# A change to a kernel

A Trainium2 kernel in raw Bass for eight cores. Each change is traced through the code before it is run; then its result is given, and at the end why.

## The inputs

From the reference program:

~~~python
kernel_name = 'mk_seq_postln_d1_jaxref_1024_cd1a77'
~~~

The reference program's inputs, by name, type and shape, before any split over the cores:

~~~text
L0_attn_x: float32 [16, 2048, 1024]
L0_attn_w_qkv: float32 [1024, 3072]
L0_attn_w_out: float32 [2048, 1024]
L0_attn_alpha: float32 [16]
L0_attn_beta: float32 [16]
L0_ffn_w_gate: int32 [3072, 1024]
L0_ffn_w_up: int32 [3072, 1024]
L0_ffn_w_down: int32 [1024, 3072]
~~~

## The kernel

This version passes the check below. Parts that the changes do not touch are left out, as marked.

~~~python
import numpy as np
import ml_dtypes
from contextlib import ExitStack
import concourse.bass as bass
import concourse.mybir as mybir
from concourse.bass_utils import run_bass_kernel_spmd
F32 = mybir.dt.float32
BF16 = mybir.dt.bfloat16
I32 = mybir.dt.int32
AF = mybir.ActivationFunctionType
OP = mybir.AluOpType
NCORE = 8
SEQ = 2
T = 2048
DM = 1024
NH = 16
ST = 512
NST = T // ST
NCH = ST // 128
NJ = DM // 128
NU = 3072 // 128
NCK = NU // 2
NPR = NJ // 2
NSG = SEQ * NST
NR = 14
NR0 = 8
NHELD = 3
W_STEPS = 2 * NJ
N_STEPS = NU
NSTEP = NSG * W_STEPS + (NSG - 1) * N_STEPS
S127_2 = float(np.float32(1.0) / (np.float32(127.0) * np.float32(127.0)))
INV_EPS = 1.0e6
CV = {
# ... lines 34 to 40 left out
PE_PRO = ("k0 q0 v0 k1 den0.0 den0.1 q1 v1 tx0 tx1 tx2 tx3 k2 hk0 den1.0 den1.1 "
# ... lines 42 to 45 left out
PE_CY = ("k0 w0 v0 w1 q0 n0.0 den0.0 n0.1 den0.1 k1 n1.0 n1.1 v1 q1 "
# ... lines 47 to 49 left out
ACT_PRO = ("ek0 eq0 ek1 rc0.0 rc0.1 eq1 ex0 ex1 ex2 ex3 ek2 rc1.0 rc1.1 xk0 "
# ... lines 51 to 55 left out
ACT_CY = ("ek0 sqa0 eq0 sqa1 rc0.0 rc0.1 ek1 sqb0 eq1 sqb1 "
# ... lines 57 to 59 left out
DVE_PRO = ("kphi0 sk0.0 sk0.1 qphi0 dr0.0 dr0.1 kv0 sv0.0 sv0.1 stc0 nu0.0 "
# ... lines 61 to 73 left out
DVE_CY = ("kphi0 sk0.0 sk0.1 z0.0 z0.1 z0.2 z0.3 kv0 sv0.0 sv0.1 z1.0 z1.1 "
# ... lines 75 to 82 left out
PE_END = ("w0 w1 n0.0 n0.1 n1.0 n1.1 g0 g1 g2 g3 g4 g5 g6 g7 g8 g9 g10 g11 "
          "g12 g13 g14 g15 g16 g17 g18 g19 g20 g21 g22 g23 f0 f1 f2 f3")
ACT_END = ("sqa0 sqa1 s0 s1 sqb0 s2 sqb1 s3 s4 s5 s6 s7 s8 s9 s10 s11 s12 s13 "
           "s14 s15 s16 s17 s18 s19 s20 s21 s22 s23 fsq0 fsq1 fsq2 fsq3")
DVE_END = ("z0.0 z0.1 z0.2 z0.3 z1.0 z1.1 nma0 z1.2 z1.3 nma1 y0 y1 r0.0 r0.1 "
# ... lines 88 to 91 left out
FROM_NEXT = ("k", "v", "q", "den", "ek", "eq", "rc", "kphi", "sk", "kv", "sv",
             "qphi", "dr", "stc", "nu", "of", "wp", "tx",
             "ex")
HELD = ("hk", "hv", "hq", "xk", "xv", "xq")
W_PARTS = {"wa": range(0, 4), "wb": range(4, 6), "wc": range(6, NJ)}
FROM_LAST = ("n", "r", "nmb", "sqb", "o")
def steps(pro, first, cyc, end):
    for cy in range(-1, NSG):
        order = pro if cy < 0 else first if cy == 0 else cyc
        for tok in (order if cy + 1 < NSG else end).split():
            kind = tok.rstrip("0123456789.")
            nums = tok[len(kind):].split(".")
            sg = cy
            if kind in FROM_NEXT:
                sg = cy + 1
            elif kind in FROM_LAST:
                sg = cy - 1
            elif kind in HELD:
                sg = 1
            if 0 <= sg < NSG:
                yield kind, sg, int(nums[0]), int(nums[-1])
def w_step(sg, h2, j):
    return (0 if sg == 0 else W_STEPS + 40 * (sg - 1)) + h2 * NJ + j
def n_step(sg, h2, m):
    return W_STEPS + 40 * sg + (W_STEPS if sg + 1 < NSG else 0) + h2 * NCK + m
def ring_source(n):
    if n < W_STEPS:
        return "w", 0, n // NJ, n % NJ
    sg, r = divmod(n - W_STEPS, 40)
    if sg + 1 < NSG:
        if r < W_STEPS:
            return "w", sg + 1, r // NJ, r % NJ
        r -= W_STEPS
    return "n", sg, r // NCK, r % NCK
def g_last(m):
    return 0
def u_last(m):
    return 0
def d_last(i):
    return 1 if i % 3 == 2 else 0
def gu_cast(kind, M):
    last = g_last if kind == "g" else u_last
    return M // NCK <= last(M % NCK)
def gu_stored(kind, M):
    last = g_last if kind == "g" else u_last
    return M // NCK == last(M % NCK)
def is_cast(n):
    kind, sg, h2, i = ring_source(n)
    return sg == 0 if kind == "w" else sg <= d_last(h2 * NCK + i)
def is_stored(n):
    kind, sg, h2, i = ring_source(n)
    return sg == (0 if kind == "w" else d_last(h2 * NCK + i))
def ring_slot(n):
    return n % NR0 if n < W_STEPS else (n - W_STEPS) % NR
def ring_last(n):
    if n < W_STEPS + NR0:
        return n - NR0
    return n - NR if n >= W_STEPS + NR else -1
def ring_next(n):
    return n + NR0 if n < W_STEPS else n + NR
def ring_loads(n):
    return 16 * sum(is_cast(k) == is_cast(n) and ring_slot(k) == ring_slot(n)
                    for k in range(n + 1))
def held(idx):
    return NPR <= idx < NPR + NHELD
def held_no(t, a):
    return 3 * a + "kvq".index(t)
def live(idx):
    return idx - min(max(idx - NPR, 0), NHELD)
def early(M):
    return 3 <= M < 6
def early_no(kind, M):
    return M - 3 + (3 if kind == "u" else 0)
def gu_before(M):
    return M - 6 if 6 <= M < 9 else M - 3
def gu_loads(kind, M):
    return 16 * sum(gu_cast(kind, k) == gu_cast(kind, M) and not early(k)
                    for k in range(M % 3, M + 1, 3))
def gu_stores(kind, M):
    return 16 * sum(gu_stored(kind, k) and not early(k)
                    for k in range(M % 3, M + 1, 3))
def ring_stores(n):
    return 16 * sum(is_stored(k) and ring_slot(k) == ring_slot(n)
                    for k in range(n + 1))
def build_nc():
    nc = bass.Bass("TRN2", target_bir_lowering=False,
                   dynamic_dma_scratch_size=8192)
    x_in = nc.dram_tensor("x", [SEQ, T, DM], F32, kind="ExternalInput").ap()
    wq_in = nc.dram_tensor("wq", [12, 128, 2048], F32,
                           kind="ExternalInput").ap()
    wo_in = nc.dram_tensor("wo", [W_STEPS, 128, 1024], F32,
                           kind="ExternalInput").ap()
    wg_in = nc.dram_tensor("wg", [NCK, 128, 2048], I32,
                           kind="ExternalInput").ap()
    wu_in = nc.dram_tensor("wu", [NCK, 128, 2048], I32,
                           kind="ExternalInput").ap()
    wd_in = nc.dram_tensor("wd", [N_STEPS, 128, 1024], I32,
                           kind="ExternalInput").ap()
    ab_in = nc.dram_tensor("ab", [1, 2 * NH], F32, kind="ExternalInput").ap()
    cv_in = nc.dram_tensor("cv", [128, 8], F32, kind="ExternalInput").ap()
    ident_in = nc.dram_tensor("ident", [128, 128], BF16,
                              kind="ExternalInput").ap()
    bones_in = nc.dram_tensor("bones", [128, 128], BF16,
                              kind="ExternalInput").ap()
    ones1_in = nc.dram_tensor("ones1", [1, 128], F32, kind="ExternalInput").ap()
    out_d = nc.dram_tensor("out", [SEQ, T, DM], F32, kind="ExternalOutput").ap()
    wq_s = nc.dram_tensor("wq_s", [12, 128, 2048], BF16, kind="Internal").ap()
    wg_s = nc.dram_tensor("wg_s", [NCK, 128, 2048], BF16, kind="Internal").ap()
    wu_s = nc.dram_tensor("wu_s", [NCK, 128, 2048], BF16, kind="Internal").ap()
    wo_s = nc.dram_tensor("wo_s", [W_STEPS, 128, 1024], BF16,
                          kind="Internal").ap()
    wd_s = nc.dram_tensor("wd_s", [N_STEPS, 128, 1024], BF16,
# ... lines 204 to 206 left out
    def sb(name, cols, dt, parts=128):
        return e(nc.sbuf_tensor(name, [parts, cols], dt))
# ... lines 209 to 216 left out
    states_sb = sb("states_sb", 32, F32)
    wq_buf = sb("wq_buf", 3 * 2048, BF16)
    wg_buf = sb("wg_buf", 3 * 2048, BF16)
    wu_buf = sb("wu_buf", 3 * 2048, BF16)
    ring = sb("ring", NR * 1024, BF16)
    xT = sb("xT", NJ * ST, BF16)
    work = sb("work", NCH * DM, F32)
    ebuf = sb("ebuf", 1024, F32)
    kphi = sb("kphi", 1024, F32)
    kvb = sb("kvb", 1024, F32)
    qb = [sb(f"qb{i}", 1024, F32) for i in range(2)]
    runs = sb("runs", 8 * ST, F32)
    denr = [sb(f"denr{i}", 1024, BF16) for i in range(2)]
    denc = [sb(f"denc{i}", 1024, F32) for i in range(2)]
    concat = sb("concat", 2 * NJ * ST, BF16)
    y1T = sb("y1T", NJ * ST, BF16)
    xy = [sb(f"xy{i}", NCH * DM, BF16) for i in range(3)]
    sgb = [sb(f"sgb{i}", ST, BF16) for i in range(4)]
    hbuf = sb("hbuf", NU * ST, BF16)
    junk = sb("junk", DM, BF16)
    stat = sb("stat", 48, F32)
    for name, (idx, val) in CV.items():
        nc.const_aps.register(F32, val, cv_sb[:, idx:idx + 1])
    A_ps = e(nc.psum_tensor("A_ps", [128, 1024], F32))
    B_ps = e(nc.psum_tensor("B_ps", [128, 1024], F32))
    C_ps = e(nc.psum_tensor("C_ps", [128, 1024], F32))
    D_ps = e(nc.psum_tensor("D_ps", [128, 1024], F32))
    def bank(c):
        return (C_ps, D_ps)[c // 2][:, (c % 2) * 512:(c % 2) * 512 + 512]
    def w_bank(sg, h2, c):
        if sg == NSG - 1 and h2 == 1:
            return f_bank(c // 2, c % 2)
        return bank(c)
    def n_bank(sg, h2, c):
        return w_bank(sg + 1, h2, c)
    def f_bank(c, h2):
        return (A_ps, B_ps, C_ps, D_ps)[c][:, h2 * 512:h2 * 512 + 512]
    def f_tile(i):
        if i < 14:
            return ring[:, i * 1024:i * 1024 + 1024]
        if i < 22:
            return runs[:, (i - 14) * 512:(i - 14) * 512 + 512].bitcast(BF16)
        return ebuf[:, (i - 22) * 512:(i - 22) * 512 + 512].bitcast(BF16)
    def ring_at(n):
        return ring[:, ring_slot(n) * 1024:ring_slot(n) * 1024 + 1024]
    def wq_home(idx, t):
        if idx == 2:
            return ring[:, NR0 * 1024 + t * 2048:NR0 * 1024 + (t + 1) * 2048]
        buf = wg_buf if idx == 0 else wu_buf if idx == 1 else wq_buf
        return buf[:, t * 2048:(t + 1) * 2048]
    def held_at(t, a):
        if a == 2:
            return wq_home(2, "kqv".index(t)).bitcast(F32)
        o = "kvq".index(t) * 2048 + a * 6144
        return hbuf[:, o:o + 2048].bitcast(F32)
    def gu_home(kind, M):
        if not early(M):
            buf = wg_buf if kind == "g" else wu_buf
            return buf[:, M % 3 * 2048:M % 3 * 2048 + 2048]
        if kind == "u" and M > 3:
            o = 6144 + (0 if M == 4 else 4096)
            return hbuf[:, o:o + 2048]
        o = (0, 4096, 6144)[M - 3] if kind == "g" else 2048
        return ring[:, o:o + 2048]
    def held_bank(n):
        if n >= 6:
            return B_ps if n == 8 else A_ps
        return (C_ps, D_ps)[n % 2]
    def t_bank(c):
        return bank(c).bitcast(BF16).rearrange("p (j t) -> p j t", j=NJ)
    def t_cols(dst, c):
        return dst.ap().rearrange("p (j t) -> p j t", j=NJ)[
            :, :, c * 128:(c + 1) * 128]
    def sem(name):
        return e(nc.semaphore(name))
    s_const = sem("s_const")
    s_x0 = [sem(f"s_x0{i}") for i in range(NCH)]
    s_xbf = [sem(f"s_xbf{i}") for i in range(NSG)]
    s_xt = sem("s_xt")
    s_yt = sem("s_yt")
    s_wq = [sem(f"s_wq{i}") for i in range(3)]
    s_wg = [sem(f"s_wg{i}") for i in range(3)]
    s_wu = [sem(f"s_wu{i}") for i in range(3)]
    s_ring = [sem(f"s_ring{i}") for i in range(NR)]
    c_wq = [sem(f"c_wq{i}") for i in range(12)]
    c_wg = [sem(f"c_wg{i}") for i in range(3)]
    c_wu = [sem(f"c_wu{i}") for i in range(3)]
    c_ring = [sem(f"c_ring{i}") for i in range(NR)]
    s_out = sem("s_out")
    s_wdl = sem("s_wdl")
    s_fin = sem("s_fin")
    st_wq = [sem(f"st_wq{i}") for i in range(12)]
    st_wg = [sem(f"st_wg{i}") for i in range(3)]
    st_wu = [sem(f"st_wu{i}") for i in range(3)]
    st_ring = [sem(f"st_ring{i}") for i in range(NR)]
    p_bc = sem("p_bc")
    p_tx = sem("p_tx")
    p_ty = sem("p_ty")
    p_k = sem("p_k")
    p_v = sem("p_v")
    p_q = sem("p_q")
    p_den = sem("p_den")
    p_held = sem("p_held")
    p_ring = sem("p_ring")
    p_g = sem("p_g")
    p_u = sem("p_u")
    p_f = sem("p_f")
    a_ex = sem("a_ex")
    a_held = sem("a_held")
    a_ey = sem("a_ey")
    a_dec = sem("a_dec")
    a_k = sem("a_k")
    a_q = sem("a_q")
    a_ln = sem("a_ln")
    a_rc = sem("a_rc")
    a_sil = sem("a_sil")
    a_sq = sem("a_sq")
    a_lnv = sem("a_lnv")
    a_rsta = sem("a_rsta")
    a_rstb = sem("a_rstb")
    v_ex = sem("v_ex")
    v_dec = sem("v_dec")
    v_dc = sem("v_dc")
    v_kphi = sem("v_kphi")
    v_kv = sem("v_kv")
    v_q = sem("v_q")
    v_scan = sem("v_scan")
    v_st = sem("v_st")
    v_dr = sem("v_dr")
    v_nu = sem("v_nu")
    v_of = sem("v_of")
    v_z = sem("v_z")
    v_add = sem("v_add")
    v_nma = sem("v_nma")
    v_nmb = sem("v_nmb")
    v_y1 = sem("v_y1")
    v_h = sem("v_h")
    v_r2 = sem("v_r2")
    v_o = sem("v_o")
    def cvap(name, parts=128):
        return cv_sb[0:parts, CV[name][0]:CV[name][0] + 1]
    def ring_landed(eng, n):
        eng.wait_ge((c_ring if is_cast(n) else s_ring)[ring_slot(n)], ring_loads(n))
    def gu_landed(eng, kind, M):
        if early(M):
            eng.wait_ge(c_wq[early_no(kind, M)], 32)
            return
        if kind == "g":
            done = c_wg if gu_cast(kind, M) else s_wg
        else:
            done = c_wu if gu_cast(kind, M) else s_wu
        eng.wait_ge(done[M % 3], gu_loads(kind, M))
    def wq_landed(eng, idx, t):
        if idx < NPR:
            eng.wait_ge(c_wq[3 * idx + t], 16)
        elif idx < 2 * NPR:
            eng.wait_ge(c_wq[9 + t], 16)
        else:
            eng.wait_ge(s_wq[t], 16 * (idx - 2 * NPR + 1))
    def wq_stored(eng, i):
        eng.wait_ge(st_wq[i], 16)
    def gu_kept(eng, kind, m):
        M = (g_last(m) if kind == "g" else u_last(m)) * NCK + m
        if early(M):
            eng.wait_ge(st_wq[early_no(kind, M)], 32)
            return
        eng.wait_ge((st_wg if kind == "g" else st_wu)[m % 3],
                    gu_stores(kind, M))
    def ring_stored(eng, n):
        if is_stored(n):
            eng.wait_ge(st_ring[ring_slot(n)], ring_stores(n))
    def wo_kept(eng, i):
        ring_stored(eng, w_step(0, i // NJ, i % NJ))
    def wd_kept(eng, i):
        ring_stored(eng, n_step(d_last(i), i // NCK, i % NCK))
    def x_t(sg):
        return xT if sg else y1T
    def two(ap):
        return ap.rearrange("p (o t) -> p o t", o=2)
    def q_twice(a, jj):
        return qb[a % 2][:, jj * 512:(jj + 1) * 512].rearrange(
            "p (o t) -> p o t", o=1).broadcast_to([128, 2, 512])
    def ks_runs(jj):
        return runs[:, jj * 2048 + 1024:jj * 2048 + 2048]
    def kv_runs(jj):
        return runs[:, jj * 2048:jj * 2048 + 1024]
    block = e(nc.Block())
    @block.sync
    def _(s):
        for dst, src in ((cv_sb, cv_in), (bones_sb, bones_in),
                         (ident_sb, ident_in), (ones1_sb, ones1_in), (ab_sb, ab_in)):
            s.dma_start(out=dst[:], in_=src).then_inc(s_const, 16)
        def store_wq(i):
            wq_landed(s, i // 3, i % 3)
            s.dma_start(out=wq_s[i], in_=wq_home(i // 3, i % 3)).then_inc(
                st_wq[i], 16)
        def store_ring(n):
            if n < NSTEP and is_stored(n):
                kind, sg, h2, i = ring_source(n)
                ring_landed(s, n)
                s.dma_start(
                    out=wo_s[h2 * NJ + i] if kind == "w" else wd_s[h2 * NCK + i],
                    in_=ring_at(n)).then_inc(st_ring[ring_slot(n)], 16)
        def x_transpose(sg):
            s.wait_ge(s_xbf[sg], 64)
            s.wait_ge(p_q, live(4 * sg))
            for c in range(NCH):
                s.dma_start(
                    out=t_cols(xT, c),
                    in_=xy[sg % 3][:, c * DM:(c + 1) * DM].rearrange(
                        "p (j f) -> p j f", j=NJ),
                    transpose=True).then_inc(s_xt, 16)
        def y1_transpose(sg):
            for c in range(NCH):
                s.wait_ge(v_y1, sg * 4 + c + 1)
                s.wait_ge(p_u, NU * sg)
                s.dma_start(
                    out=t_cols(y1T, c),
                    in_=xy[sg % 3][:, c * DM:(c + 1) * DM].rearrange(
                        "p (j f) -> p j f", j=NJ),
                    transpose=True).then_inc(s_yt, 16)
        def load_wq(idx, t):
            i = 3 * (idx % NPR) + t
            wq_stored(s, i)
            if idx == 2 * NPR:
                wq_stored(s, 9 + t)
            s.wait_ge((p_k, p_q, p_v)[t], live(idx))
            s.dma_start(out=wq_buf[:, t * 2048:(t + 1) * 2048],
                        in_=wq_s[i]).then_inc(s_wq[t], 16)
        def load_gu(M):
            sg, m = divmod(M, NCK)
            slot = M % 3
            for kind, buf, src, used, done in (
                    ("g", wg_buf, wg_s, p_g, s_wg),
                    ("u", wu_buf, wu_s, p_u, s_wu)):
                if gu_cast(kind, M):
                    continue
                gu_kept(s, kind, m)
                if gu_stored(kind, M - 3):
                    gu_kept(s, kind, (M - 3) % NCK)
                s.wait_ge(used, 2 * (M - 2))
                s.dma_start(out=buf[:, slot * 2048:(slot + 1) * 2048],
                            in_=src[m]).then_inc(done[slot], 16)
        def store_gu(kind, M):
            if M >= NSG * NCK or not gu_stored(kind, M):
                return
            st = (st_wg if kind == "g" else st_wu)[M % 3]
            if early(M):
                st = st_wq[early_no(kind, M)]
            gu_landed(s, kind, M)
            s.dma_start(out=(wg_s if kind == "g" else wu_s)[M % NCK],
                        in_=gu_home(kind, M)).then_inc(st, 16)
        def load_ring(n):
            if n >= NSTEP or is_cast(n):
                return
            kind, sg, h2, i = ring_source(n)
            i += h2 * (NJ if kind == "w" else NCK)
            if kind == "w":
                wo_kept(s, i)
            else:
                wd_kept(s, i)
            if ring_last(n) >= 0:
                s.wait_ge(p_ring, ring_last(n) + 1)
                ring_stored(s, ring_last(n))
            else:
                s.wait_ge(v_kv, NPR + NHELD)
                s.wait_ge(a_q, NPR + NHELD)
            if W_STEPS <= n < W_STEPS + NR0:
                kind2, M = (("g", 3), ("u", 3), ("g", 4), ("g", 5))[
                    (n - W_STEPS) // 2]
                s.wait_ge(p_g if kind2 == "g" else p_u, 2 * M + 2)
                gu_kept(s, kind2, M)
            s.dma_start(out=ring_at(n), in_=(wo_s if kind == "w" else wd_s)[i]
                        ).then_inc(s_ring[ring_slot(n)], 16)
        def load_f(i):
            if i == 0:
                s.wait_ge(p_ring, NSTEP)
            elif i == 14:
                s.wait_ge(v_of, 2 * NPR * NSG)
            elif i == 22:
                s.wait_ge(v_q, NPR * NSG)
            wd_kept(s, i)
            s.dma_start(out=f_tile(i), in_=wd_s[i]).then_inc(s_wdl, 16)
        def store_last(c):
            r0 = (NST - 1) * ST + c * 128
            s.wait_ge(v_o, 4 * (NSG - 1) + c + 1)
            s.dma_start(out=out_d[SEQ - 1, r0:r0 + 128, :],
                        in_=work[:, c * DM:(c + 1) * DM]).then_inc(s_fin, 16)
        for i in range(12):
            store_wq(i)
        for n in range(NR0):
            store_ring(n)
        for M in (0, 2, 1):
            store_gu("g", M)
        for M in (0, 2, 1):
            store_gu("u", M)
        for kind, sg, a, b in steps("", PE_C0, PE_CY, PE_END):
            if kind in ("k", "v", "q"):
                idx = sg * NPR + a
                if idx + 1 < NPR * NSG:
                    load_wq(idx + 1, "kqv".index(kind))
                if kind == "q" and a == NPR - 1 and sg + 1 < NSG:
                    x_transpose(sg + 1)
            elif kind == "hk":
                for n in range(NR0, NR0 + 4):
                    store_ring(n)
            elif kind == "hv":
                for n in range(NR0 + 4, 2 * NR0):
                    store_ring(n)
            elif kind == "w" and sg:
                for j in range(NJ):
                    store_ring(w_step(sg, a, j) + 6)
                    load_ring(ring_next(w_step(sg, a, j)))
            elif kind == "n":
                for m in range(6 * b, 6 * b + 6):
                    store_ring(n_step(sg, a, m) + 6)
                    load_ring(ring_next(n_step(sg, a, m)))
                if a == 0 and b == 0 and sg + 1 < NSG:
                    y1_transpose(sg + 1)
            elif kind == "g" and a % 2 == 1:
                m = a // 2
                if sg == 0 and m == 0:
                    store_gu("u", 4)
                    store_gu("g", 3)
                    store_gu("u", 3)
                elif sg == 0 and m == 1:
                    store_gu("g", 4)
                    store_gu("g", 5)
                    store_gu("u", 5)
                elif sg == 0 and (m < 5 or 8 <= m < 11):
                    store_gu("g", m + (4 if m < 5 else 1))
                    store_gu("u", m + (4 if m < 5 else 1))
                if sg == 0 and m == 6:
                    for n in range(W_STEPS, W_STEPS + NR):
                        load_ring(n)
                M = sg * NCK + m + 3
                if M < NSG * NCK:
                    load_gu(M)
                if sg == NSG - 1 and a < 16:
                    for i in range(3):
                        load_f(m * 3 + i)
            elif kind == "f":
                store_last(a)
        s.wait_ge(s_fin, 64)
    @block.gpsimd
    def _(g):
        def cast_x(sg):
            sq, st = divmod(sg, NST)
            if sg >= 3:
                g.wait_ge(v_r2, 8 * (sg - 2))
            for c in range(NCH):
                r0 = st * ST + c * 128
                g.dma_start(out=xy[sg % 3][:, c * DM:(c + 1) * DM],
                            in_=x_in[sq, r0:r0 + 128, :]).then_inc(
                                s_xbf[sg], 16)
        def cast_x0():
            for c in range(NCH):
                g.dma_start(out=xy[0][:, c * DM:(c + 1) * DM],
                            in_=x_in[0, c * 128:c * 128 + 128, :]).then_inc(
                                s_x0[c], 16)
        def cast_wq(i):
            g.dma_start(out=wq_home(i // 3, i % 3),
                        in_=wq_in[i]).then_inc(c_wq[i], 16)
        def cast_gu(kind, M):
            if M >= NSG * NCK or not gu_cast(kind, M):
                return
            slot = M % 3
            buf, src, used, done = ((wg_buf, wg_in, p_g, c_wg) if kind == "g"
                                    else (wu_buf, wu_in, p_u, c_wu))
            if M >= 3:
                g.wait_ge(used, 2 * (gu_before(M) + 1))
                if gu_stored(kind, gu_before(M)):
                    gu_kept(g, kind, gu_before(M) % NCK)
            else:
                a = 0 if kind == "g" else 1
                g.wait_ge((p_k, p_q, p_v)[M], a + 1)
                g.wait_ge(p_held, held_no("kqv"[M], a) + 1)
                wq_stored(g, 3 * a + M)
            g.dma_start(out=buf[:, slot * 2048:(slot + 1) * 2048],
                        in_=src[M % NCK]).then_inc(done[slot], 16)
        def cast_early(kind, M):
            if kind == "u" and M == 4:
                g.wait_ge(a_k, NPR + 2)
            elif kind == "u" and M == 5:
                g.wait_ge(a_q, NPR + 2)
            else:
                n = NJ + (2 if kind == "u" else (0, 4, 6)[M - 3])
                g.wait_ge(p_ring, n + 2)
                ring_stored(g, n)
                ring_stored(g, n + 1)
            g.dma_start(out=gu_home(kind, M),
                        in_=(wg_in if kind == "g" else wu_in)[M]).then_inc(
                            c_wq[early_no(kind, M)], 16)
        def cast_ring(n):
            if n >= NSTEP or not is_cast(n):
                return
            kind, sg, h2, i = ring_source(n)
            if ring_last(n) >= 0:
                g.wait_ge(p_ring, ring_last(n) + 1)
                ring_stored(g, ring_last(n))
            src = wo_in[h2 * NJ + i] if kind == "w" else wd_in[h2 * NCK + i]
            g.dma_start(out=ring_at(n), in_=src).then_inc(
                c_ring[ring_slot(n)], 16)
        def store_out(sg):
            sq, st = divmod(sg, NST)
            for c in range(NCH):
                r0 = st * ST + c * 128
                g.wait_ge(v_o, 4 * sg + c + 1)
                g.dma_start(out=out_d[sq, r0:r0 + 128, :],
                            in_=work[:, c * DM:(c + 1) * DM]).then_inc(
                                s_out, 16)
        cast_x0()
        for i in range(6):
            cast_wq(i)
        cast_x(1)
        for i in range(6, 12):
            cast_wq(i)
        for n in range(NR0):
            cast_ring(n)
        for M in (0, 2, 1):
            cast_gu("g", M)
        for M in (0, 2, 1):
            cast_gu("u", M)
        for n in range(NR0, NR0 + 6):
            cast_ring(n)
        for kind, sg, a, b in steps("", PE_C0, PE_CY, PE_END):
            if kind == "w":
                for j in range(6 if sg == 0 and a == 0 else 0, NJ):
                    cast_ring(ring_next(w_step(sg, a, j)))
                if sg == 0:
                    for early_kind, M in (("g", 3), ("u", 4), ("u", 3),
                                          ("g", 4), ("g", 5), ("u", 5)):
                        cast_early(early_kind, M)
                    cast_x(2)
            elif kind == "n":
                for m in range(6 * b, 6 * b + 6):
                    cast_ring(ring_next(n_step(sg, a, m)))
            elif kind == "g" and a % 2 == 1:
                m = a // 2
                M = sg * NCK + m + (6 if sg == 0 and m < 3 else 3)
                if sg or not 3 <= m < 6:
                    cast_gu("g", M)
                    cast_gu("u", M)
                if sg and a == 3:
                    store_out(sg - 1)
                    if sg + 2 < NSG:
                        cast_x(sg + 2)
        g.wait_ge(s_out, 64 * (NSG - 1))
    @block.tensor
    def _(t):
        t.wait_ge(v_dec, 1)
        t.wait_ge(s_const, 80)
        t.matmul(A_ps[:, 0:2 * NH], ones1_sb[:], dtmp_sb[:], start=True,
                 stop=True).then_inc(p_bc, 1)
        def qkv_group(sg, wts, ps):
            for sub in range(2):
                woff = sub * 1024
                for ki in range(NJ):
                    m = t.matmul(
                        ps[:, sub * 512:sub * 512 + 512],
                        wts[:, woff + ki * 128:woff + (ki + 1) * 128],
                        x_t(sg)[:, ki * ST:(ki + 1) * ST],
                        start=(ki == 0), stop=(ki == NJ - 1))
            return m
        def transposes(src, c, done):
            for j in range(NJ):
                m = t.transpose(t_bank(c)[:, j, :],
                                src[:, c * DM + j * 128:c * DM + j * 128 + 128],
                                ident_sb[:])
            m.then_inc(done, 1)
        def unit(kind, U, ps):
            wbuf = gu_home(kind, U // 2)
            woff = U % 2 * 1024
            for ki in range(NJ):
                m = t.matmul(
                    ps[:, U % 2 * 512:U % 2 * 512 + 512],
                    wbuf[:, woff + ki * 128:woff + (ki + 1) * 128],
                    y1T[:, ki * ST:(ki + 1) * ST],
                    start=(ki == 0), stop=(ki == NJ - 1))
            return m
        for c in range(NCH):
            t.wait_ge(s_x0[c], 16)
            transposes(xy[0], c, p_tx)
        n_kv = n_den = 0
        for kind, sg, a, b in steps(PE_PRO, PE_C0, PE_CY, PE_END):
            idx = sg * NPR + a
            if kind == "k":
                if a == 0 and sg == 0:
                    t.wait_ge(v_ex, NCH)
                elif a == 0:
                    t.wait_ge(s_xt, 64 * (sg - 1))
                if idx == 0:
                    t.wait_ge(v_dc, 1)
                elif idx == NPR + NHELD:
                    t.wait_ge(a_held, 3 * NHELD - 1)
                else:
                    t.wait_ge(a_q, idx)
                wq_landed(t, idx, 0)
                qkv_group(sg, wq_home(idx, 0), A_ps).then_inc(p_k, 1)
            elif kind == "v":
                if n_kv:
                    t.wait_ge(v_kv, n_kv)
                if n_den:
                    t.wait_ge(a_ln, n_den)
                wq_landed(t, idx, 2)
                qkv_group(sg, wq_home(idx, 2), B_ps).then_inc(p_v, 1)
                n_kv = idx + 1
            elif kind == "q":
                t.wait_ge(a_k, idx + 1)
                wq_landed(t, idx, 1)
                qkv_group(sg, wq_home(idx, 1), A_ps).then_inc(p_q, 1)
            elif kind in ("hk", "hv", "hq"):
                n = held_no(kind[1], a)
                if n < 2:
                    t.wait_ge(a_ex, NCH)
                elif n < 6:
                    t.wait_ge(a_held, n - 1)
                elif n == 6:
                    t.wait_ge(a_q, NPR)
                elif n == 7:
                    t.wait_ge(a_held, 7)
                else:
                    t.wait_ge(v_kv, n_kv)
                    t.wait_ge(a_ln, n_den)
                wq_landed(t, a, "kqv".index(kind[1]))
                qkv_group(sg, wq_home(a, "kqv".index(kind[1])),
                          held_bank(n)).then_inc(p_held, 1)
            elif kind == "den":
                t.wait_ge(v_dr, 2 * idx + b + 1)
                t.wait_ge(v_kv, n_kv)
                if n_den:
                    t.wait_ge(a_ln, n_den)
                if idx == NPR + 1 and b == 0:
                    t.wait_ge(a_held, 3 * NHELD)
                for dec in range(2):
# ... lines 752 to 765 left out
            elif kind in ("w", "wp") or kind in W_PARTS:
# ... lines 767 to 771 left out
                for j in js:
# ... lines 773 to 776 left out
                    for dec in range(2):
                        kt = dec * NJ + j
                        for c in range(NCH):
                            if j == 0 and dec == 0:
                                if h2 == 1 and sg == NSG - 1:
                                    t.wait_ge(a_q, NPR * NSG)
                                    t.wait_ge(a_ln, 2 * NPR * NSG)
                                elif h2 == 1:
                                    t.wait_ge(v_z, 8 * sg + c + 1)
# ... lines 786 to 793 left out
                                concat[:, kt * ST + c * 128:
                                       kt * ST + (c + 1) * 128],
                                ring_at(n)[:, dec * 512:dec * 512 + 512],
                                start=(j == 0 and dec == 0),
                                stop=(j == NJ - 1 and dec == 1))
                    m.then_inc(p_ring, 1)
            elif kind == "n":
                for k in range(6 * b, 6 * b + 6):
                    n = n_step(sg, a, k)
                    ring_landed(t, n)
                    for half in range(2):
                        kt = 2 * k + half
                        for c in range(NCH):
                            if kt == 0:
                                if sg == NSG - 2:
                                    t.wait_ge(
                                        v_z, 8 * (sg + 1) + 4 * a + c + 1)
                                elif a == 1:
                                    t.wait_ge(v_r2, 8 * sg + c + 1)
                                else:
                                    t.wait_ge(v_z, 8 * (sg + 1) + 4 + c + 1)
                            m = t.matmul(
                                n_bank(sg, a, c),
                                hbuf[:, kt * ST + c * 128:
                                     kt * ST + (c + 1) * 128],
                                ring_at(n)[:, half * 512:half * 512 + 512],
                                start=(kt == 0), stop=(kt == NU - 1))
                    m.then_inc(p_ring, 1)
            elif kind == "g":
                U = sg * NU + a
                M = U // 2
                if a == 0 and sg == 0:
                    t.wait_ge(a_ey, NCH)
                elif a == 0:
                    t.wait_ge(s_yt, 64 * sg)
                r_done = 8 * (sg - 1) + (4 if sg + 1 < NSG else 0) + a + 1
                if a >= 2:
                    t.wait_ge(a_sil, U - 1)
                elif sg:
                    t.wait_ge(v_r2, r_done)
                gu_landed(t, "g", M)
                unit("g", U, C_ps).then_inc(p_g, 1)
                if a >= 2:
                    t.wait_ge(v_h, U - 1)
                elif sg:
                    t.wait_ge(v_r2, r_done + 2)
                gu_landed(t, "u", M)
                unit("u", U, D_ps).then_inc(p_u, 1)
            elif kind == "f":
                if a == 0:
                    t.wait_ge(s_wdl, 16 * N_STEPS)
                if a < 2:
                    t.wait_ge(v_r2, 8 * (NSG - 2) + 4 + 2 * a + 2)
                elif a == 2:
                    t.wait_ge(a_sil, NU * NSG)
                for h2 in range(2):
                    for kt in range(NU):
                        if a == 0 and h2 == 0:
                            t.wait_ge(v_h, NU * sg + kt + 1)
                        m = t.matmul(
                            f_bank(a, h2),
                            hbuf[:, kt * ST + a * 128:kt * ST + a * 128 + 128],
                            f_tile(h2 * NCK + kt // 2)[
                                :, kt % 2 * 512:kt % 2 * 512 + 512],
                            start=(kt == 0), stop=(kt == NU - 1))
                    m.then_inc(p_f, 1)
    @block.scalar
    def _(s):
        s.wait_ge(s_const, 80)
        s.activation(dtmp_sb[:], ab_sb[:], AF.Sigmoid).then_inc(a_dec, 1)
        s.wait_ge(a_dec, 1)
        s.activation(dtmp_sb[:], dtmp_sb[:], AF.Relu,
                     bias=cvap("neg_eps8", 1)).then_inc(a_dec, 1)
        s.activation(ebuf[0:1, 0:2 * NH], ab_sb[:], AF.Exp).then_inc(a_dec, 1)
        n_sq = n_lnv = 0
        for kind, sg, a, b in steps(ACT_PRO, ACT_C0, ACT_CY, ACT_END):
            idx = sg * NPR + a
            n = 2 * idx + b
            if kind == "ex":
                s.wait_ge(p_tx, NCH + a + 1)
                s.activation(t_cols(xT, a), t_bank(a), AF.Copy).then_inc(
                    a_ex, 1)
            elif kind == "ey" and sg == 0:
                s.wait_ge(p_ty, a + 1)
                s.activation(t_cols(y1T, a), t_bank(a), AF.Copy).then_inc(
                    a_ey, 1)
            elif kind in ("xk", "xv", "xq"):
                n = held_no(kind[1], a)
                s.wait_ge(p_held, n + 1)
                if n >= 6:
                    wq_stored(s, 6 + "kqv".index(kind[1]))
                s.activation(held_at(kind[1], a), held_bank(n)[:],
                             AF.Copy).then_inc(a_held, 1)
            elif kind == "ek":
                if held(idx):
                    s.wait_ge(a_held, held_no("k", a) + 1)
                else:
                    s.wait_ge(p_k, live(idx) + 1)
                k_from = held_at("k", a) if held(idx) else A_ps[:]
                if idx:
                    s.wait_ge(v_q, idx)
                else:
                    s.wait_ge(a_dec, 3)
                s.activation(ebuf[:], k_from, AF.Exp)
                if idx:
                    s.wait_ge(v_kv, idx)
                s.activation(kphi[:], k_from, AF.Relu).then_inc(a_k, 1)
            elif kind == "eq":
                if held(idx):
                    s.wait_ge(a_held, held_no("q", a) + 1)
                else:
                    s.wait_ge(p_q, live(idx) + 1)
                q_from = held_at("q", a) if held(idx) else A_ps[:]
                s.wait_ge(v_kphi, idx + 1)
                s.activation(ebuf[:], q_from, AF.Exp)
                if idx > 1:
                    s.wait_ge(v_nu, 2 * (idx - 1))
                s.activation(qb[a % 2][:], q_from, AF.Relu).then_inc(a_q, 1)
            elif kind == "rc":
                s.wait_ge(p_den, n + 1)
                if n > 1:
                    s.wait_ge(v_of, n - 1)
                s.activation(denc[b][:], B_ps[:], AF.Ln,
                             bias=cvap("tiny")).then_inc(a_ln, 1)
                s.wait_ge(a_ln, n + 1)
                s.activation(denc[b][:], denc[b][:], AF.Exp,
                             scale=-1.0).then_inc(a_rc, 1)
            elif kind in ("sqa", "sqb"):
                so = 0 if kind == "sqa" else 24
                if kind == "sqa":
                    s.wait_ge(v_nma, 2 * sg + a + 1)
                else:
                    s.wait_ge(v_nmb, 2 * sg + a + 1)
                for c in (2 * a, 2 * a + 1):
                    if n_sq:
                        s.wait_ge(a_sq, n_sq)
                    s.activation(
                        junk[:], work[:, c * DM:(c + 1) * DM],
                        AF.Square, bias=stat[:, so + 8 + c:so + 9 + c],
                        accum_out=stat[:, so + 12 + c:so + 13 + c]
                    ).then_inc(a_sq, 1)
                    n_sq += 1
                s.wait_ge(a_sq, n_sq)
                rs = stat[:, so + 16 + 2 * a:so + 18 + 2 * a]
                s.activation(rs, stat[:, so + 12 + 2 * a:so + 14 + 2 * a],
                             AF.Ln, bias=cvap("eps_ln"),
                             scale=cvap("inv_dm")).then_inc(a_lnv, 1)
                n_lnv += 1
                s.wait_ge(a_lnv, n_lnv)
                s.activation(rs, rs, AF.Exp, scale=cvap("neghalf")).then_inc(
                    a_rsta if kind == "sqa" else a_rstb, 1)
            elif kind == "fsq":
                s.wait_ge(v_nmb, 2 * sg + a + 1)
                s.wait_ge(a_sq, n_sq)
                s.activation(
                    junk[:], work[:, a * DM:(a + 1) * DM], AF.Square,
                    bias=stat[:, 32 + a:33 + a],
                    accum_out=stat[:, 36 + a:37 + a]).then_inc(a_sq, 1)
                n_sq += 1
                s.wait_ge(a_sq, n_sq)
                rs = stat[:, 40 + a:41 + a]
                s.activation(rs, stat[:, 36 + a:37 + a], AF.Ln,
                             bias=cvap("eps_ln"),
                             scale=cvap("inv_dm")).then_inc(a_lnv, 1)
                n_lnv += 1
                s.wait_ge(a_lnv, n_lnv)
                s.activation(rs, rs, AF.Exp, scale=cvap("neghalf")).then_inc(
                    a_rstb, 1)
            elif kind == "s":
                U = sg * NU + a
                s.wait_ge(p_g, U + 1)
                if U >= 4:
                    s.wait_ge(v_h, U - 3)
                s.activation(sgb[U % 4][:],
                             C_ps[:, U % 2 * 512:U % 2 * 512 + 512], AF.Silu,
                             scale=cvap("inv127")).then_inc(a_sil, 1)
    @block.vector
    def _(v):
        v.wait_ge(a_dec, 2)
        v.tensor_scalar(dtmp_sb[:], dtmp_sb[:], 1e-8, None,
# ... lines 974 to 988 left out
        def scans(sg, a, jj, src, dst, kd):
            j = 2 * a + jj
            for dec in range(2):
                sidx = j * 4 + kd * 2 + dec
                v.tensor_tensor_scan(
                    dst[:, dec * 512:(dec + 1) * 512],
                    dcols_sb[:, dec * 8 + j:dec * 8 + j + 1]
                    .broadcast_to([128, 512]),
                    src[:, jj * 512:(jj + 1) * 512],
                    0.0 if sg % NST == 0 else states_sb[:, sidx:sidx + 1],
                    OP.mult, OP.add).then_inc(v_scan, 1)
        n_add = 0
        for kind, sg, a, b in steps(DVE_PRO, DVE_C0, DVE_CY, DVE_END):
            idx = sg * NPR + a
            n = 2 * idx + b
            if kind == "kphi":
# ... lines 1005 to 1013 left out
            elif kind == "kv":
# ... lines 1015 to 1017 left out
                else:
                    v.wait_ge(p_v, live(idx) + 1)
                v.tensor_tensor(kvb[:], kphi[:],
                                held_at("v", a) if held(idx) else B_ps[:],
# ... lines 1022 to 1094 left out
            elif kind == "h":
                U = sg * NU + a
# ... lines 1097 to 1158 left out
def _prep_weights(w_qkv, w_out, w_gate, w_up, w_down):
    def tile_kmaj(w, t):
        return (w[:, t * 128:(t + 1) * 128].reshape(NJ, 128, 128)
                .transpose(1, 0, 2).reshape(128, NJ * 128))
    wq = np.empty((12, 128, 2048), dtype=np.float32)
    for pr in range(NPR):
        for t, first in enumerate((8, 0, 16)):
            for sub in range(2):
# ... lines 1167 to 1204 left out
    for name, (idx, val) in CV.items():
# ... lines 1206 to 1220 left out
def kernel(L0_attn_x, L0_attn_w_qkv, L0_attn_w_out, L0_attn_alpha,
           L0_attn_beta, L0_ffn_w_gate, L0_ffn_w_up, L0_ffn_w_down):
    in_maps = make_inputs(L0_attn_x, L0_attn_w_qkv, L0_attn_w_out,
                          L0_attn_alpha, L0_attn_beta, L0_ffn_w_gate,
                          L0_ffn_w_up, L0_ffn_w_down)
    nc = build_nc()
    res = run_bass_kernel_spmd(nc, in_maps, core_ids=list(range(NCORE)))
    out = np.concatenate(
        [np.asarray(r["out"], dtype=np.float32) for r in res.results], axis=0)
    return out.reshape(16, T, DM)
~~~

## The check

Each version is built for the chip and then run in the instruction-level simulator with its race detector on. The run must end, and the outputs must be finite and agree with the reference within bounds. A version can fail by a data race, a semaphore race, a deadlock, NaN or inf, wrong values, a read of memory that it has not written, or a refusal by the build. The simulator fills memory that was never written with NaN and refuses most reads of bytes that still belong to an earlier tile.

## Change 1, to the kernel above

~~~diff
--- before.py
+++ after.py
@@ -305,7 +305,8 @@
     s_out = sem("s_out")
     s_wdl = sem("s_wdl")
     s_fin = sem("s_fin")
-    st_wq = [sem(f"st_wq{i}") for i in range(12)]
+    st_wq = [sem(f"st_wq{i}") for i in range(6)]
+    st_wqt = [sem(f"st_wqt{i}") for i in range(3)]
     st_wg = [sem(f"st_wg{i}") for i in range(3)]
     st_wu = [sem(f"st_wu{i}") for i in range(3)]
     st_ring = [sem(f"st_ring{i}") for i in range(NR)]
@@ -371,14 +372,16 @@
             eng.wait_ge(c_wq[3 * idx + t], 16)
         elif idx < 2 * NPR:
             eng.wait_ge(c_wq[9 + t], 16)
+        elif idx < 3 * NPR:
+            eng.wait_ge(c_wq[9 + t], 16 * (idx - 2 * NPR + 2))
         else:
-            eng.wait_ge(s_wq[t], 16 * (idx - 2 * NPR + 1))
+            eng.wait_ge(s_wq[t], 16 * (idx - 3 * NPR + 1))
     def wq_stored(eng, i):
-        eng.wait_ge(st_wq[i], 16)
+        eng.wait_ge(st_wqt[i % 3], 16 * (i // 3 + 1))
     def gu_kept(eng, kind, m):
         M = (g_last(m) if kind == "g" else u_last(m)) * NCK + m
         if early(M):
-            eng.wait_ge(st_wq[early_no(kind, M)], 32)
+            eng.wait_ge(st_wq[early_no(kind, M)], 16)
             return
         eng.wait_ge((st_wg if kind == "g" else st_wu)[m % 3],
                     gu_stores(kind, M))
@@ -407,9 +410,10 @@
                          (ident_sb, ident_in), (ones1_sb, ones1_in), (ab_sb, ab_in)):
             s.dma_start(out=dst[:], in_=src).then_inc(s_const, 16)
         def store_wq(i):
-            wq_landed(s, i // 3, i % 3)
-            s.dma_start(out=wq_s[i], in_=wq_home(i // 3, i % 3)).then_inc(
-                st_wq[i], 16)
+            wq_landed(s, 2 * NPR + i // 3, i % 3)
+            s.dma_start(out=wq_s[i],
+                        in_=wq_home(2 * NPR + i // 3, i % 3)).then_inc(
+                            st_wqt[i % 3], 16)
         def store_ring(n):
             if n < NSTEP and is_stored(n):
                 kind, sg, h2, i = ring_source(n)
@@ -437,8 +441,10 @@
                     transpose=True).then_inc(s_yt, 16)
         def load_wq(idx, t):
             i = 3 * (idx % NPR) + t
+            if idx < 3 * NPR:
+                return
             wq_stored(s, i)
-            if idx == 2 * NPR:
+            if idx == 3 * NPR:
                 wq_stored(s, 9 + t)
             s.wait_ge((p_k, p_q, p_v)[t], live(idx))
             s.dma_start(out=wq_buf[:, t * 2048:(t + 1) * 2048],
@@ -502,8 +508,6 @@
             s.wait_ge(v_o, 4 * (NSG - 1) + c + 1)
             s.dma_start(out=out_d[SEQ - 1, r0:r0 + 128, :],
                         in_=work[:, c * DM:(c + 1) * DM]).then_inc(s_fin, 16)
-        for i in range(12):
-            store_wq(i)
         for n in range(NR0):
             store_ring(n)
         for M in (0, 2, 1):
@@ -515,6 +519,8 @@
                 idx = sg * NPR + a
                 if idx + 1 < NPR * NSG:
                     load_wq(idx + 1, "kqv".index(kind))
+                if 2 * NPR <= idx + 1 < 3 * NPR:
+                    store_wq(3 * (idx + 1 - 2 * NPR) + "kqv".index(kind))
                 if kind == "q" and a == NPR - 1 and sg + 1 < NSG:
                     x_transpose(sg + 1)
             elif kind == "hk":
@@ -591,7 +597,6 @@
                 a = 0 if kind == "g" else 1
                 g.wait_ge((p_k, p_q, p_v)[M], a + 1)
                 g.wait_ge(p_held, held_no("kqv"[M], a) + 1)
-                wq_stored(g, 3 * a + M)
             g.dma_start(out=buf[:, slot * 2048:(slot + 1) * 2048],
                         in_=src[M % NCK]).then_inc(done[slot], 16)
         def cast_early(kind, M):
@@ -640,7 +645,17 @@
         for n in range(NR0, NR0 + 6):
             cast_ring(n)
         for kind, sg, a, b in steps("", PE_C0, PE_CY, PE_END):
-            if kind == "w":
+            if kind in ("k", "v", "q"):
+                idx = sg * NPR + a + 1
+                if 2 * NPR <= idx < 3 * NPR:
+                    t = "kqv".index(kind)
+                    g.wait_ge((p_k, p_q, p_v)[t], live(idx))
+                    if idx > 2 * NPR:
+                        wq_stored(g, 3 * (idx - 1 - 2 * NPR) + t)
+                    g.dma_start(out=wq_buf[:, t * 2048:(t + 1) * 2048],
+                                in_=wq_in[3 * (idx - 2 * NPR) + t]).then_inc(
+                                    c_wq[9 + t], 16)
+            elif kind == "w":
                 for j in range(6 if sg == 0 and a == 0 else 0, NJ):
                     cast_ring(ring_next(w_step(sg, a, j)))
                 if sg == 0:
@@ -880,8 +895,6 @@
             elif kind in ("xk", "xv", "xq"):
                 n = held_no(kind[1], a)
                 s.wait_ge(p_held, n + 1)
-                if n >= 6:
-                    wq_stored(s, 6 + "kqv".index(kind[1]))
                 s.activation(held_at(kind[1], a), held_bank(n)[:],
                              AF.Copy).then_inc(a_held, 1)
             elif kind == "ek":
~~~

### Trace

1. The diff hunk by hunk.
   - `st_wq` shrinks from 12 to 6, and `st_wqt[3]` is new.
   - `wq_landed` gains a branch for idx 8..11 on `c_wq[9 + t]`, and `s_wq` counts from idx 12.
   - `wq_stored` counts on `st_wqt`.
   - `gu_kept` waits for 16 on early tiles.
   - `store_wq` reads `wq_buf` for idx 8..11.
   - `load_wq` returns below idx 12, and its extra wait moves to idx 12.
   - The 12 stores at the head of sync go, and stores appear in its loop.
   - `cast_gu` loses a `wq_stored`.
   - gpsimd casts `wq_in` again into `wq_buf` in its loop.
   - The scalar `xk/xv/xq` copies lose a `wq_stored` for n >= 6.

2. Semaphore arrays. Early tiles use `early_no`: g gives 0..2 and u gives 3..5, so six entries suffice. Formerly each had a wq store and a gu store, hence 32. Now only `store_gu` increments them, and `gu_kept` asks 16. `c_wq[0..5]` still receive two casts, so the 32 in `gu_landed` holds. Three fewer semaphores are allocated.

3. Can the second increment on `c_wq[0..5]` disturb a wait for 16, now that sync's wait on it is gone? The remaining waiters are PE's idx 0, 1 and the held groups a = 0, 1. Before `cast_early`, the gpsimd queue passes `cast_gu` M = 0, 2, 1 for both kinds, each with `g.wait_ge(p_held, held_no("kqv"[M], a) + 1)` and the p_k/p_q/p_v wait. All six tiles are covered, so every such wait is past.

4. Removed WAR waits. The `wq_stored` in `cast_gu` protected a store's read of `wg_buf`/`wu_buf`; no store reads them now. The PE reads are covered by the two waits above. The scalar one protected slots 8..13 of `ring`, home of idx 2: the copy for k, a = 2 writes `wq_home(2, 0)`, the tile that the held k matmul read. `s.wait_ge(p_held, n + 1)` follows that matmul, and the Trainium skill's TensorE page states that matmuls complete in program order, so the earlier sg 0 reader is done too, provided the group order follows the sequence begun in `PE_PRO` (k2 precedes hk0).

5. First trip of the new cast. sync and gpsimd iterate with an empty prologue, so the first k/v/q is in `PE_C0` with sg = 1. Pairs 4..6 are held, leaving idx 7. gpsimd computes idx = 8 and waits p_k >= `live(8)` = 5: four groups of sg 0 plus group 7. That group was the last reader of tile 9 in `wq_buf`. For t = 1, 2 the tuple `(p_k, p_q, p_v)[t]` agrees with "kqv". The cast raises `c_wq[9]` from 16 to 32, and `wq_landed(8)` asks 16*(0+2) = 32.

6. Middle and last trips. For idx 9 gpsimd waits p_k >= 6 and `wq_stored(g, 0 + t)`, which is `st_wqt[t]` >= 16: the store of idx 8 has finished reading. Then `c_wq[9]` becomes 48, as asked. At idx 11 the wait is `st_wqt` >= 48 and the cast makes 80; 16*(3+2) = 80. Store 9 + t makes 64.

7. Could one increment satisfy another's wait? Cast idx n+1 waits for store n, which waits for cast n, so `c_wq[9 + t]` and `st_wqt[t]` never have two DMAs in flight. The skill's DMA page warns of two flights sharing a semaphore; this chain prevents it.

8. Loads. `load_wq(12, t)` waits `st_wqt` >= 16 for its source and, by `if idx == 3 * NPR`, >= 64, so idx 11's store has read `wq_buf`. `live(12)` = 9 counts group 11. `s_wq` becomes 16, and `wq_landed(12)` asks 16. Idx 13 asks 32 and 32 comes. The last, idx 31, asks 320, the twentieth load. `wq_s` is never read before its store. `wq_home` for idx >= 3 gives `wq_buf`, so stores, casts and matmuls share one address.

9. Legality. The cast from F32 to BF16 is issued by gpsimd, where the skill's DMA page puts casts. The store is a plain BF16 copy on sync.

10. Does sync deadlock at its new store? At position k it waits for gpsimd's cast at the same position, which waits for PE at that position and an earlier sync store. In `PE_C0`, gpsimd may sit in `cast_early` on `ring_stored(g, n)` for n up to 15. sync stores 12..15 at `hv`. PE's idx 7 waits a_held >= 3*NHELD - 1 = 8, so all held v groups lie before k3, and those stores precede sync's k3. `p_ring` >= 16 needs only the attention output steps on PE; the transpose of sg 2 and later loads behind sync's k3 are not needed for them. No cycle.

11. If `w0` lay after k3, gpsimd would wait for PE's k3 first, while sync stands at `hv` for cast 14. PE does not need 14 before its own `w` groups, so it proceeds.

12. Cycle sg = 1. gpsimd's ring casts wait `ring_stored(n)`, which sync issues six steps earlier, so the coupling stays forward. At g, a = 3, gpsimd also waits `v_o` in `store_out(0)`. If k2 lies after g3 in `PE_CY`, the cast of idx 11 and sync's store now wait behind output 0. A cycle would need DVE's `o` of sg 0 to stand after work of pair 3 or late `h` units. The rest of `PE_CY` and `DVE_CY` is left out. What is printed: n1.1 stands before v1 in `PE_CY`; `sqb1` follows `eq1` in `ACT_CY`; g0..g3 of sg 1 wait `v_r2`. So the inputs of `o` come early, and nothing printed puts `o` late.

13. Weighing. Counts, buffer reuse and sources all agree at first, middle and last trip. The riskiest new access is the gpsimd overwrite of `wq_buf`; `g.wait_ge((p_k, p_q, p_v)[t], live(idx))` with `wq_stored(g, 3 * (idx - 1 - 2 * NPR) + t)` closes it. A residual doubt is a stall cycle through `store_out` in the unprinted order. The forecast is that the version passes.

Verdict before the run: it passes the check (chance of passing: 83 in 100).

### Result

The version passed the check. It also gave the right result on a Trainium2 chip.

## Why change 1 passed

A near version failed with a semaphore race:

~~~text
SemaphoreRace: SP (I-127) waits for semaphore $173 st_wq0 >= 16, which can be met by SP (I-96) (incremented it to 16) and also by SP (I-100) (incremented it to 32): on hardware the wait may pass after either.
~~~

From that version to this one:

~~~diff
--- before.py
+++ after.py
@@ -306,5 +306,6 @@
     s_wdl = sem("s_wdl")
     s_fin = sem("s_fin")
-    st_wq = [sem(f"st_wq{i}") for i in range(12)]
+    st_wq = [sem(f"st_wq{i}") for i in range(6)]
+    st_wqt = [sem(f"st_wqt{i}") for i in range(3)]
     st_wg = [sem(f"st_wg{i}") for i in range(3)]
     st_wu = [sem(f"st_wu{i}") for i in range(3)]
@@ -377,5 +378,5 @@
             eng.wait_ge(s_wq[t], 16 * (idx - 3 * NPR + 1))
     def wq_stored(eng, i):
-        eng.wait_ge(st_wq[i], 32 if i < 6 else 16)
+        eng.wait_ge(st_wqt[i % 3], 16 * (i // 3 + 1))
     def gu_kept(eng, kind, m):
         M = (g_last(m) if kind == "g" else u_last(m)) * NCK + m
@@ -413,5 +414,5 @@
             s.dma_start(out=wq_s[i],
                         in_=wq_home(2 * NPR + i // 3, i % 3)).then_inc(
-                            st_wq[i], 16)
+                            st_wqt[i % 3], 16)
         def store_ring(n):
             if n < NSTEP and is_stored(n):
~~~

It holds because no awaited count on `st_wq` or `st_wqt` can be met by either of two unordered stores.

The change delays the twelve `wq` stores into the loop, the first three of them into the same cycle as the early gate and up stores. The near version counted both kinds on `st_wq[i]`, with `gu_kept` asking 16 and `wq_stored` asking 32 for i < 6. Its message says that an SP wait for `st_wq0` >= 16 (I-127) could be met by I-96 or by I-100, both on SP. In that version only `store_gu("g", 3)` and `store_wq(0)` raise `st_wq[0]`, and only `gu_kept` asks it for 16; the message names no source lines, and which store came first depends on `PE_C0`, which is left out. Two DMAs in flight on one count do not show which has landed: the Trainium skill's DMA page asks for one semaphore per in-flight slot. That agrees with the message.

Here `st_wq` has six entries, raised only by `store_gu` of early tiles, once each. The `wq` stores use `st_wqt[i % 3]`, four per semaphore. Each store waits for its cast, and from idx 9 that cast waits through `wq_stored(g, 3 * (idx - 1 - 2 * NPR) + t)` for the previous store, so the counts 16, 32, 48 and 64 are reached one at a time.

The trace in hindsight. The forecast was right. Step 2 (`st_wq` left to `store_gu`) and step 7 (the cast and store chain) decided it.

Step 12 is false in "g0..g3 of sg 1 wait `v_r2`". Only a = 0 and 1 do: `if a >= 2` waits `a_sil` for g and `v_h` for u. For sg 1 the g units wait for 5 and 6 and the u units for 7 and 8.

Step 4 is too wide in "no store reads them now". `store_gu` still reads `wg_buf` and `wu_buf` through `gu_home`; only the `wq` stores no longer do. The removed wait guarded only those, and `cast_gu` still waits through `gu_kept` before it overwrites a stored gate or up tile.

These counts check: `live(8)` = 5, `live(12)` = 9, casts to 80, stores to 64, last load 320.

Steps 4, 5, 10, 11 and 12 lean on the partly omitted orders. The pass settles the open doubt about a stall through `store_out` for the simulated program, and the chip run gave the right result.

To carry over. When delayed DMA stores are counted on a semaphore that other stores also raise, check that each wait's count has only one possible set of increments. Either separate the semaphores or find what orders each increment that a wait does not count after that wait or after the increments that it counts.
